# A change to a kernel

A Trainium2 kernel in Tile for eight cores. Each change is traced through the code before it is run; then its result is given, and at the end why.

## The inputs

From the reference program:

~~~python
kernel_name = 'mk_seq_preln_d1_jaxref_r8_8492e7'
~~~

The reference program's inputs, by name, type and shape, before any split over the cores:

~~~text
L0_attn_x: bfloat16 [2, 1024, 128]
L0_attn_h_filter: bfloat16 [4, 128]
L0_attn_g_filter: bfloat16 [4, 128]
L0_attn_h_synth: bfloat16 [4, 128]
L0_attn_g_synth: bfloat16 [4, 128]
L0_attn_norm_gamma: bfloat16 [128]
L0_attn_norm_beta: bfloat16 [128]
L0_ffn_gate_w: bfloat16 [16, 128]
L0_ffn_up_w: bfloat16 [16, 512, 128]
L0_ffn_up_b: bfloat16 [16, 512]
L0_ffn_gw: bfloat16 [16, 512, 128]
L0_ffn_gb: bfloat16 [16, 512]
L0_ffn_down_w: bfloat16 [16, 128, 512]
L0_ffn_down_b: bfloat16 [16, 128]
L0_ffn_sh_gate_w: bfloat16 [256, 128]
L0_ffn_sh_up_w: bfloat16 [256, 128]
L0_ffn_sh_down_w: bfloat16 [128, 256]
~~~

## The kernel

This version passes the check below. Parts that the changes do not touch are left out, as marked.

~~~python
import concourse.bass as bass
from concourse import mybir
F32 = mybir.dt.float32
F16 = mybir.dt.float16
BF16 = mybir.dt.bfloat16
I32 = mybir.dt.int32
ALU = mybir.AluOpType
ACT = mybir.ActivationFunctionType
G8 = [list(range(8))]
LN_EPS = 1e-5
ATT_EPS = 1e-6
CAP = 256
WARM = dict(wa=8, wb=0, wd=0, we=1, wf=2, wg=2, wi=6, wk=4, wl=1, ws0=1, ws1=5, ws2=4, wq=0, wp=1)
NPASS = 3
BIG = 4096
def input_shard_spec():
    e8 = ("core_a", "core_b", "hbm")
    return {
        "L0_attn_x": ("core_a", None, None),
        "L0_ffn_up_w": (e8, None, None),
        "L0_ffn_up_b": (e8, None),
        "L0_ffn_gw": (e8, None, None),
        "L0_ffn_gb": (e8, None),
        "L0_ffn_down_w": (e8, None, None),
        "L0_ffn_down_b": (e8, None),
    }
def kernel(tc, ins, outs):
    nc = tc.nc
    with tc.manual_schedule():
        _body(tc, nc, ins, outs[0])
def _body(tc, nc, ins, out):
    V, S, P, T = nc.vector, nc.scalar, nc.gpsimd, nc.tensor
    x = ins["L0_attn_x"]
    ds = bass.ds
# ... lines 35 to 38 left out
    ):
        def ct(shape, dt, name):
            return cp.tile(shape, dt, name=name)
        def wt(shape, dt, name):
            return wp.tile(shape, dt, name=name)
        def ps1(shape, name, dt=F32):
            return pp.tile(shape, dt, name=name, tag="one", bufs=4)
# ... lines 46 to 50 left out
        V.memset(dz[:], 0.0)
        def warm(key, full):
            n = full.shape[-1]
            for i in range(WARM.get(key, 0)):
                T.matmul(full, lhsT=dz[:, 0:128], rhs=dz[:, 0:n], start=True, stop=True)
# ... lines 56 to 88 left out
        nc.sync.dma_start(out=shd[:], in_=ins["L0_ffn_sh_down_w"][:, :])
        def iota(shape, pattern, name, dt=F32, base=0, cm=0):
            t_ = ct(shape, dt, name)
            P.iota(t_[:], pattern=pattern, base=base, channel_multiplier=cm, allow_small_or_imprecise_dtypes=True)
            return t_
        irow = iota([128, 128], [[1, 128]], "irow")
        pcol = iota([128, 1], [[0, 1]], "pcol", cm=1)
        pi = iota([128, 2], [[0, 2]], "pi", dt=I32, cm=1)
        i8 = iota([128, 16, 8], [[1, 16], [0, 8]], "i8")
        epst = ct([128, 3], F32, "epst")
        V.memset(epst[:, 0:1], LN_EPS)
        V.memset(epst[:, 1:2], 1e-12)
        V.memset(epst[:, 2:3], ATT_EPS / 256)
        idh = ct([128, 128], F16, "idh")
        idb = ct([128, 128], BF16, "idb")
        V.tensor_scalar(out=idb[:], in0=irow[:], scalar1=pcol[:], scalar2=None, op0=ALU.is_equal)
        V.tensor_scalar(out=idh[:], in0=irow[:], scalar1=pcol[:], scalar2=None, op0=ALU.is_equal)
        pi8 = ct([128, 4], I32, "pi8")
        for i, (a_, o_) in enumerate(((3, ALU.logical_shift_right), (63, ALU.bitwise_and), (31, ALU.bitwise_and), (5, ALU.logical_shift_right))):
            V.tensor_scalar(out=pi8[:, i:i + 1], in0=pi[:, 0:1], scalar1=a_, scalar2=None, op0=o_)
        pf8 = ct([128, 4], F32, "pf8")
        V.tensor_copy(pf8[:], pi8[:])
        brk = ct([128, 6], F32, "brk")
        cof = ct([128, 2, 6], F32, "cof")
        for i, (k_, c_, l_) in enumerate(((0, 4, 36), (4, -2, -2), (8, -1, -1), (24, 1, 1), (28, 2, 2), (-1, 0, -32))):
            V.memset(brk[:, i:i + 1], float(k_))
            V.memset(cof[:, 0, i:i + 1], c_ / 32)
            V.memset(cof[:, 1, i:i + 1], l_ / 32)
        bsum = wt([128, 3, 6], F32, "bsum")
        for i, o_ in enumerate((ALU.max, ALU.is_equal, ALU.is_lt)):
            V.scalar_tensor_tensor(out=bsum[:, i], in0=brk[:], scalar=pf8[:, 2:3], in1=cof[:, i // 2], op0=o_, op1=ALU.mult)
        tdd = ct([128, 3], F32, "tdd")
        V.tensor_reduce(out=tdd[:], in_=bsum[:], axis=mybir.AxisListType.X, op=ALU.add)
        V.tensor_scalar(out=tdd[:, 0:1], in0=tdd[:, 0:1], scalar1=-3.0, scalar2=None, op0=ALU.add)
        pid = nc.partition_id()
        q = pid % 4
        b4 = pid // 4
        e01 = ct([128, 2], F32, "e01")
        V.memset(e01[:, 0:1], 0.0)
        V.memset(e01[:, 1:2], 1.0)
        fac = ct([128, 4], F32, "fac")
        V.memset(fac[:], 1024.0 - CAP)
        V.memset(fac[:, 1:4:2], 2 * (1024.0 - CAP))
        tau2 = ct([128, 2], F32, "tau2")
        ktab = ct([128, 2], F32, "ktab")
        tabA = ct([128, 8], F32, "tabA")
        def search_tables():
            for i in range(2):
                V.scalar_tensor_tensor(out=tau2[:, i:i + 1], in0=pf8[:, 3:4], scalar=2.0, in1=tdd[:, 0:1], op0=(ALU.is_lt, ALU.is_ge)[i], op1=ALU.mult)
                V.tensor_scalar(out=ktab[:, i:i + 1], in0=pf8[:, 3:4], scalar1=-2.0 * i, scalar2=None, op0=ALU.add)
            es = wt([128, 2], F32, "es")
            V.tensor_scalar(out=es[:], in0=e01[:], scalar1=ktab[:, ds(pid % 2, 1)], scalar2=None, op0=ALU.is_equal)
            V.tensor_copy(tabA[:, 0:1], tdd[:, 2:3])
            V.tensor_copy(tabA[:, 1:2], tdd[:, 1:2])
            V.tensor_scalar(out=tabA[:, 2:3], in0=tdd[:, 1:2], scalar1=1.0 / 64, scalar2=None, op0=ALU.mult)
            V.scalar_tensor_tensor(out=tabA[:, 3:4], in0=tdd[:, 1:2], scalar=-1.0 / 64, in1=tdd[:, 2:3], op0=ALU.mult, op1=ALU.add)
            V.tensor_scalar(out=tabA[:, 4:6], in0=es[:], scalar1=tabA[:, 3:4], scalar2=None, op0=ALU.mult)
            V.tensor_scalar(out=tabA[:, 6:8], in0=es[:], scalar1=tabA[:, 2:3], scalar2=None, op0=ALU.mult)
        onesh = ct([128, 512], F16, "onesh")
        P.memset(onesh[:], 1.0)
        msk1 = ct([128, 520], F32, "msk1")
        P.memset(msk1[:], 1.0)
        P.memset(msk1[:, 0:3], 0.0)
        P.memset(msk1[:, 515:520], 0.0)
        msk2 = ct([1, 260], F16, "msk2")
        P.memset(msk2[:], 0.0)
        P.memset(msk2[:, 0:1], -30000.0)
# ... lines 156 to 166 left out
        P.memset(db[:], 0.0)
        nc.sync.dma_start(out=db[0:1, :], in_=ins["L0_ffn_down_b"][:, :].rearrange("e d -> (e d)").unsqueeze(0))
        hTa = ct([128, 8, 256], F16, "hTa")
        hNa = ct([128, 8, 256], F16, "hNa")
        eoa = [ct([128, 8, 128], F16, "eoa%d" % i) for i in range(4)]
        posd = nc.dram_tensor("posd", [8, 4, 128], F16, kind="Internal")
# ... lines 173 to 175 left out
        cntr = ct([128, 8, 1], F32, "cntr")
        xo = xt[:, ds(q, 1), :, :].rearrange("p a j c -> p (a j) c")
        xhq = xh[:, ds(q, 1), :].rearrange("p a c -> p (a c)")
        mkw = ct([128, 136], F32, "mkw")
        P.tensor_copy(mkw[:], msk1[:, ds(q * 128, 136)])
        mk2 = ct([128, 67], F32, "mk2")
        P.tensor_copy(mk2[:], msk3[:, ds(q * 64, 67)])
        st1 = wt([128, 3, 6], F32, "st1")
        for j in range(2):
# ... lines 185 to 189 left out
        V.bn_stats(out=st1[0:64, 2, :], in_=xhq)
        V.bn_aggr(out=mv1[0:64, 2, :], in_=st1[0:64, 2, :])
# ... lines 192 to 196 left out
        D = ct([128, 18, 128], F16, "D")
# ... lines 198 to 200 left out
        xnh = wt([64, 128], F16, "xnh")
        xps = ps1([128, 2, 128], "xps", F16)
        xhp = ps1([128, 64], "xhp", F16)
        for j in range(2):
            V.tensor_scalar(out=xn[:, j, :], in0=xo[:, j, :], scalar1=mv1[:, j, 0:1], scalar2=rs1[:, j:j + 1],
                            op0=ALU.subtract, op1=ALU.mult)
            T.transpose(xps[:, j, :], xn[:, j, :], idh[:])
        V.tensor_copy(fT[:, 0:8], fps[:])
        P.tensor_scalar(out=D[:, 3, :], in0=idh[:], scalar1=fT[:, 3:4], scalar2=None, op0=ALU.mult)
        V.tensor_scalar(out=xnh[:], in0=xhq, scalar1=mv1[0:64, 2, 0:1], scalar2=rs1[0:64, 2:3], op0=ALU.subtract, op1=ALU.mult)
        warm("wd", l1f[:])
        T.transpose(xhp[:], xnh[:], idh[0:64, 0:64])
        for i in range(3):
            V.tensor_scalar(out=D[:, i, :], in0=idh[:], scalar1=fT[:, i:i + 1], scalar2=None, op0=ALU.mult)
        xnT = ct([128, 276], F16, "xnT")
        S.copy(xnT[:, 8:264].rearrange("c (p j) -> c j p", j=2), xps[:])
        S.copy(xnT[:, 0:8], xhp[:, 0:8])
        S.copy(xnT[:, 264:275], xhp[:, 32:43])
        S.preload_act_table_set("natural_log_exp_and_others")
        DH = [D[:, k, :] for k in range(4)]
        DG = [D[:, 4 + k, :] for k in range(4)]
        DHS = [D[:, 8 + k, :] for k in range(5)]
        DGS = [D[:, 13 + k, :] for k in range(5)]
        fps2 = ps1([128, 8], "fpsb", BF16)
        T.transpose(fps2[:], fb[:], idb[0:8, 0:8])
        for k in range(4):
            T.matmul(l1p, lhsT=DH[k], rhs=xnT[:, ds(1 + k, 136, 2)], start=(k == 0), stop=(k == 3))
        V.tensor_copy(fT[:, 8:16], fps2[:])
        fS = ct([128, 2, 5], F32, "fS")
        f2 = fT[:, 8:16].rearrange("p (s k) -> p s k", s=2)
        V.tensor_tensor(out=fS[:, :, 3:5], in0=f2[:, :, 0:3:2], in1=f2[:, :, 1:4:2], op=ALU.add)
        V.tensor_tensor(out=fS[:, :, 1:2], in0=f2[:, :, 1:2], in1=f2[:, :, 2:3], op=ALU.add)
        V.tensor_copy(fS[:, :, 0:3:2], f2[:, :, 0:4:3])
        l1s = wt([128, 136], F16, "l1s")
        V.tensor_tensor(out=l1s[:], in0=l1p, in1=mkw[:], op=ALU.mult)
# ... lines 236 to 238 left out
        for k in range(4):
            T.matmul(ltN, lhsT=l1s[:, ds(2 + k, 64, 2)], rhs=DH[k], start=(k == 0), stop=(k == 3))
        for i in range(4, 8):
            V.tensor_scalar(out=D[:, i, :], in0=idh[:], scalar1=fT[:, i:i + 1], scalar2=None, op0=ALU.mult)
# ... lines 243 to 248 left out
        warm("wf", kvf[:])
        def mkD(i, eng):
            if eng is S:
                S.mul(D[:, 8 + i, :], idh[:], fS[:, i // 5, i % 5:i % 5 + 1])
            else:
                V.tensor_scalar(out=D[:, 8 + i, :], in0=idh[:], scalar1=fS[:, i // 5, i % 5:i % 5 + 1], scalar2=None, op0=ALU.mult)
# ... lines 255 to 261 left out
        V.scalar_tensor_tensor(out=qN[:], in0=exN[:], scalar=1.0, in1=reN[:], op0=ALU.min, op1=ALU.add)
        bmask = ct([128, 128], F32, "bmask")
        V.tensor_scalar(out=bmask[:], in0=i8[:].rearrange("p a b -> p (a b)"), scalar1=pf8[:, 0:1],
                        scalar2=1.0 / 256, op0=ALU.is_equal, op1=ALU.mult)
        T.matmul(kvp, lhsT=qN[:], rhs=vN[:, 0:129], start=True, stop=True)
        kvb = wt([128, 128], F32, "kvb")
        V.tensor_tensor(out=kvb[:], in0=kvp[:, 0:128], in1=bmask[:], op=ALU.mult)
        S.copy(kvc[:, 8:9], kvp[:, 128:129])
        V.tensor_reduce(out=kvc[:, 0:8], in_=kvb[:].rearrange("p (a b) -> p b a", b=8), axis=mybir.AxisListType.X, op=ALU.add)
        with (
            tc.collective(replica_groups=G8, shared_outs=[kva[:], cntr[:], hTa[:], hNa[:], eoa[0][:], eoa[1][:], eoa[2][:], eoa[3][:], posd, fall[:]], sems=12) as cc,
        ):
# ... lines 274 to 292 left out
            with tc.psum_pool(name="pw", bufs=1) as pw:
                gps = pw.tile([128, 32], BF16, name="gps", tag="w", bufs=2)
# ... lines 295 to 317 left out
                qT = wt([128, 67], F16, "qT")
                V.scalar_tensor_tensor(out=qT[:], in0=exT[:], scalar=1.0, in1=reT[:], op0=ALU.min, op1=ALU.add)
                for i in (8, 9, 5, 6):
                    mkD(i, S)
# ... lines 322 to 330 left out
                def wtrans(dst, srcs, name):
                    pt_ = pw.tile([128, 512], BF16, name=name, tag="w", bufs=2)
                    for i, s_ in enumerate(srcs):
                        T.transpose(pt_[:, 128 * i:128 * i + 128], s_, idb[:])
                    S.copy(dst, pt_[:, 0:128 * len(srcs)])
                S.activation(bnd[:], nps[:], ACT.Ln, scale=128 * 1.05, bias=epst[:, 1:2])
                S.activation(bnd[:], bnd[:], ACT.Exp, scale=0.5)
                gsb = ct([128, 18], F32, "gsb")
                V.tensor_copy(gsb[:, 2:18], gps[:, 16:32])
                wN = ct([128, 2], F16, "wN")
                V.tensor_copy(wN[:], gps[:, ds(pid * 2, 2)])
                wB4 = ct([128, 4, 4, 32], F16, "wB4")
                P.tensor_copy(wB4[:].rearrange("p b e k -> p (b e) k"), w16[:].unsqueeze(2).broadcast_to([128, 16, 32]))
                wB = ct([128, 128], F16, "wB")
                P.tensor_copy(wB[:].rearrange("p (e k) -> p e k", e=2), wN[:].unsqueeze(2).broadcast_to([128, 2, 64]))
                imh = ct([128, 2, 64], F32, "imh")
                P.iota(imh[:], pattern=[[1, 2], [0, 64]], base=0, channel_multiplier=0, allow_small_or_imprecise_dtypes=True)
                jrow = ct([128, 2, 64], F32, "jrow")
                P.iota(jrow[:], pattern=[[0, 2], [1, 64]], base=0, channel_multiplier=0, allow_small_or_imprecise_dtypes=True)
                cc.wait_inc(s_kv, 16, acquire=[kva[:]])
                kvs = wt([128, 9], F32, "kvs")
                V.tensor_reduce(out=kvs[:], in_=kva[:, ds(b4 * 4, 4), 0:9].rearrange("p r f -> p f r"), axis=mybir.AxisListType.X, op=ALU.add)
                zm = wt([128, 128], F16, "zm")
                V.tensor_scalar(out=zm[:], in0=bmask[:], scalar1=kvs[:, 8:9], scalar2=None, op0=ALU.mult)
                kvm = wt([128, 128], F16, "kvm")
                V.scalar_tensor_tensor(out=kvm[:].rearrange("p (a b) -> p a b", b=8), in0=bmask[:].rearrange("p (a b) -> p a b", b=8), scalar=256.0,
                                       in1=kvs[:, 0:8].unsqueeze(1).broadcast_to([128, 16, 8]), op0=ALU.mult, op1=ALU.mult)
                lo = [pw.tile([128, 128], F32, name="lo%d" % i, tag="lo%d" % i, bufs=1) for i in range(2)]
                taps1 = (((3, 0), (4, 1)), ((0, 0), (1, 1), (2, 2)))
                for par in range(2):
                    for i, (c, o) in enumerate(taps1[par]):
                        T.matmul(lw[par], lhsT=DGS[c], rhs=h2s[:, o:o + 65], start=(i == 0), stop=False)
                den = ps1([128, 67], "den")
                num = ps1([128, 67], "num")
                T.matmul(den[:], lhsT=zm[:], rhs=qT[:], start=True, stop=True)
                T.matmul(num[:], lhsT=kvm[:], rhs=qT[:], start=True, stop=True)
                for i in (3, 4, 0, 1, 2):
                    mkD(i, V)
                taps0 = (((0, 0), (1, 1), (2, 2)), ((3, 1), (4, 2)))
                for par in range(2):
                    T.matmul(lo[par][:], lhsT=xnT[:, ds(8 + par, 128, 2)], rhs=idh[:], start=True, stop=False)
                    for c, o in taps0[par]:
                        T.matmul(lo[par][:], lhsT=h1s[:, o:o + 128], rhs=DGS[c], start=False, stop=False)
                rd = wt([128, 67], F32, "rd")
                S.activation(rd[:], den[:], ACT.Ln, bias=epst[:, 2:3])
                S.activation(rd[:], rd[:], ACT.Exp, scale=-1.0)
                at = wt([128, 67], F16, "at")
                S.preload_act_table_set("abs_reciprocal_sqrt_and_small")
                wtrans(shT[:], [shg[:, 0, :], shg[:, 1, :], shu[:, 0, :], shu[:, 1, :]], "shp")
                V.tensor_tensor(out=at[:], in0=num[:], in1=rd[:], op=ALU.mult)
                thr4 = wt([128, 4], F32, "thr4")
                bd2 = bnd[:].rearrange("p (b h) -> p h b", h=2)
                search_tables()
                V.tensor_scalar(out=thr4[:], in0=bd2[:, 0], scalar1=tau2[:, 0:1], scalar2=None, op0=ALU.mult)
                V.scalar_tensor_tensor(out=thr4[:], in0=bd2[:, 1], scalar=tau2[:, 1:2], in1=thr4[:], op0=ALU.mult, op1=ALU.add)
                own = wt([128, 2], F32, "own")
                V.tensor_copy(own[:, 0:1], bnd[:, ds(pid, 1)])
                V.tensor_copy(own[:, 1:2], fac[:, ds(pid // 2, 1)])
                wtrans(shdT[:], [shd[:, 0:128], shd[:, 128:256]], "shdp")
                W0 = lambda: wtrans(gwT[:, 0, :], [gw[:, 0, t, :] for t in range(4)], "gwp0")
                W1 = lambda: wtrans(uwT[:, 0, :], [uw[:, 0, t, :] for t in range(4)], "uwp0")
                l1w = wt([128, 130], F16, "l1w")
                for par in range(2):
                    n_ = len(taps1[par])
                    for i, (c, o) in enumerate(taps1[par]):
                        T.matmul(lw[par], lhsT=DHS[c], rhs=at[:, o:o + 65], start=False, stop=(i == n_ - 1))
                    V.tensor_tensor(out=l1w[:].rearrange("c (i s) -> c s i", s=2)[:, par, :], in0=lw[par],
                                    in1=mkw[:, 2:132].rearrange("c (i s) -> c s i", s=2)[:, par, :], op=ALU.mult)
                for par in range(2):
                    n_ = len(taps0[par])
                    for i, (c, o) in enumerate(taps0[par]):
                        T.matmul(lo[par][:], lhsT=l1w[:, o:o + 128], rhs=DHS[c], start=False, stop=(i == n_ - 1))
                st2 = wt([128, 2, 6], F32, "st2")
                mv2 = wt([128, 2, 2], F32, "mv2")
# ... lines 405 to 431 left out
                for j in range(2):
                    V.tensor_scalar(out=h16[:, 128 * j:128 * j + 128], in0=x1[:, j, :], scalar1=mv3[:, j, 0:1], scalar2=rs3[:, j:j + 1],
                                    op0=ALU.subtract, op1=ALU.mult)
                    T.transpose(hps[j][:], h16[:, 128 * j:128 * j + 128], idh[:])
                S.copy(hT[:, 0:128], hps[0][:])
                V.tensor_copy(hT[:, 128:256], hps[1][:])
                cc.remote_dma_broadcast_einops(hTa[:], hT[:], remote_sem=s_hT, repeat="R p f -> S p R f")
            with tc.psum_pool(name="pl", bufs=1, reuse_waits="tile") as pl:
                def ps2(shape, name, dt=F32):
                    return pl.tile(shape, dt, name=name, tag="two", bufs=2)
# ... lines 442 to 446 left out
                for b in range(4):
                    T.matmul(lgL[b % 2][:, 256 * (b // 2):256 * (b // 2) + 256], lhsT=wB4[:, b].rearrange("p e k -> p (e k)"), rhs=hT[:], start=True, stop=True)
                for b in range(0, 4, 2):
                    c0 = 128 * b
                    V.tensor_scalar(out=jkD[:, c0:c0 + 256], in0=lgL[0][:, c0:c0 + 256], scalar1=thr4[:, b:b + 1], scalar2=-128.0, op0=ALU.is_lt, op1=ALU.add,
                                    accum_out=cn4[:, b:b + 1])
                    S.activation(jkA[:, c0:c0 + 256], lgL[1][:, c0:c0 + 256], ACT.Sign, scale=-1.0, bias=thr4[:, b + 1:b + 2], accum_out=cn4[:, b + 1:b + 2])
                V.tensor_copy(cn8[:].rearrange("p (b h) f -> p b (h f)", h=2), cn4[:].unsqueeze(2).broadcast_to([128, 4, 2]))
                cc.remote_dma_broadcast_einops(cntr[:], cn8[:], remote_sem=s_ct, rearrange="R p S f -> S p R f")
                S.preload_act_table_set("silu_and_others")
                cc.remote_dma_broadcast_einops(hNa[:], h16[:], remote_sem=s_hN, repeat="R p f -> S p R f")
                warm("wk", lgf[:])
                m1 = ct([128, 128], F16, "m1")
                V.tensor_scalar(out=m1[:], in0=imh[:].rearrange("p a b -> p (a b)"), scalar1=ktab[:, ds(pid % 2, 1)], scalar2=None, op0=ALU.is_equal)
                m2 = ct([128, 128], F16, "m2")
                V.scalar_tensor_tensor(out=m2[:], in0=jrow[:].rearrange("p a b -> p (a b)"), scalar=1.0 / 64, in1=m1[:], op0=ALU.mult, op1=ALU.mult)
                bhalf = ct([128, 128], F16, "bhalf")
                V.tensor_copy(bhalf[:].rearrange("p (e k) -> p e k", e=2), hm[:, :, 0:64])
                umat = ct([128, 128], F16, "umat")
                uimat = ct([128, 128], F16, "uimat")
                V.tensor_scalar(out=umat[:], in0=irow[:], scalar1=pcol[:], scalar2=None, op0=ALU.is_gt)
                V.tensor_scalar(out=uimat[:], in0=irow[:], scalar1=pcol[:], scalar2=None, op0=ALU.is_ge)
                ones_n = ct([128, 128], F16, "ones_n")
                P.memset(ones_n[:], -1.0)
                cbig = ct([128, 64], F16, "cbig")
                P.memset(cbig[:], BIG / 128)
                ibig = ct([128, 128], F16, "ibig")
                P.tensor_scalar(out=ibig[:], in0=idh[:], scalar1=-float(BIG), scalar2=None, op0=ALU.mult)
                ubig = ct([128, 128], F16, "ubig")
                P.tensor_tensor(out=ubig[:], in0=umat[:], in1=ibig[:], op=ALU.add)
                umat_n = ct([128, 128], F16, "umat_n")
                uimat_n = ct([128, 128], F16, "uimat_n")
                ubig_n = ct([128, 128], F16, "ubig_n")
                for dst_, src_ in ((umat_n, umat), (uimat_n, uimat), (ubig_n, ubig)):
                    P.tensor_scalar(out=dst_[:], in0=src_[:], scalar1=-1.0, scalar2=None, op0=ALU.mult)
                slot = ct([128, 2], F32, "slot")
                V.tensor_scalar(out=slot[:, 0:1], in0=pcol[:], scalar1=0.0, scalar2=None, op0=ALU.add)
                V.tensor_scalar(out=slot[:, 1:2], in0=pcol[:], scalar1=128.0, scalar2=None, op0=ALU.add)
                P.tensor_copy(itab4[:], itab[:].unsqueeze(2).broadcast_to([128, 256, 4]))
                cc.wait_inc(s_hT, 16, acquire=[hTa[:]])
                lgB = [ps2([128, 1024], "lgB%d" % i) for i in range(2)]
                for c in range(4):
                    T.matmul(lgB[c // 2][:, 512 * (c % 2):512 * (c % 2) + 512], lhsT=wB[:],
                             rhs=hTa[:, 2 * c:2 * c + 2, :].rearrange("p a b -> p (a b)"), start=True, stop=True)
                lgn = lgf[:, 0:32].rearrange("p (a b) -> p a b", b=2)
                lgs = wt([128, 2, 2, 8], F32, "lgs")
                lgc = wt([128, 2, 2, 2, 8], F32, "lgc")
                lgd = wt([128, 2, 2, 2, 8], F32, "lgd")
                thr = wt([128, NPASS], F32, "thr")
                cnt = wt([128, 2, NPASS], F32, "cnt")
                flg = wt([128, NPASS], F16, "flg")
                fl8 = wt([128, 8], F16, "fl8")
                csum = wt([128, 1], F32, "csum")
                sb = wt([128, 6], F32, "sb")
                cfl = wt([128, 2], F32, "cfl")
                ns = wt([128, 2, 2], F32, "ns")
                mk = wt([128, 2, 2, 2, 8], F16, "mk")
                nne = [None] * NPASS
                def wsp(i):
                    pt_ = ps1([128, 512], "wsp%d" % i, BF16)
                    for t in range(4):
                        T.transpose(pt_[:, 128 * t:128 * t + 128], uw[:, 1, t, :] if i == 0 else dw[:, i - 1, 128 * t:128 * t + 128], idb[:])
                    return pt_, (uwT[:, 1, :], dwT[:, 0, :], dwT[:, 1, :])[i]
                def count(i):
                    V.tensor_scalar(out=jkD[:], in0=lgB[0][:], scalar1=thr[:, i:i + 1], scalar2=CAP - 512.0 - 1024.0, op0=ALU.is_lt, op1=ALU.add,
                                    accum_out=cnt[:, 0, i:i + 1])
                    S.activation(jkA[:], lgB[1][:], ACT.Sign, scale=-1.0, bias=thr[:, i:i + 1], accum_out=cnt[:, 1, i:i + 1])
                def flags(i):
                    V.scalar_tensor_tensor(out=flg[:, i:i + 1], in0=cnt[:, 1, i:i + 1], scalar=-0.5, in1=cnt[:, 0, i:i + 1],
                                           op0=ALU.mult, op1=ALU.is_ge)
                    nn = None
                    if i + 1 < NPASS:
                        nnf = ps1([128, 512], "nn%d" % i)
                        nn = nnf[:, 0:1]
                        warm("ws%d" % i, nnf[:])
                        T.matmul(nn, lhsT=bhalf[:], rhs=flg[:, i:i + 1], start=True, stop=True)
                    nnef = ps1([128, 512], "nne%d" % i)
                    nne[i] = nnef[:, 0:2]
                    if i + 1 == NPASS:
                        warm("ws%d" % i, nnef[:])
                    for e in range(2):
                        T.matmul(nne[i][:, e:e + 1], lhsT=hm[:, e, :], rhs=flg[:, i:i + 1], start=True, stop=True)
                    return nn
                cc.wait_inc(s_ct, 16, acquire=[cntr[:]])
                V.tensor_reduce(out=csum[:], in_=cntr[:].rearrange("p r f -> p f r"), axis=mybir.AxisListType.X, op=ALU.add)
                V.scalar_tensor_tensor(out=fl8[:], in0=csum[:].broadcast_to([128, 8]), scalar=own[:, 1:2], in1=tabA[:], op0=ALU.is_le, op1=ALU.mult)
                nf = [ps1([128, 512], "nf%d" % i) for i in range(2)]
                warm("ws0", nf[0][:])
                T.matmul(nf[0][:, 0:1], lhsT=m1[:], rhs=fl8[:, 0:1], start=True, stop=False)
                T.matmul(nf[0][:, 0:1], lhsT=m2[:], rhs=fl8[:, 1:2], start=False, stop=True)
                T.matmul(nf[1][:, 0:1], lhsT=m1[:], rhs=fl8[:, 3:4], start=True, stop=False)
                T.matmul(nf[1][:, 0:1], lhsT=m2[:], rhs=fl8[:, 2:3], start=False, stop=True)
                T.matmul(nf[1][:, 1:2], lhsT=m1[:], rhs=fl8[:, 2:3], start=True, stop=True)
                T.matmul(nf[1][:, 2:6], lhsT=onesh[:, 0:128], rhs=fl8[:, 4:8], start=True, stop=True)
                V.tensor_scalar(out=thr[:, 1:2], in0=nf[0][:, 0:1], scalar1=own[:, 0:1], scalar2=None, op0=ALU.mult)
                count(1)
                for r in range(8):
                    for par in range(2):
                        T.matmul(lgn[:, 2 * r + par, :], lhsT=hTa[:, r, 128 * par:128 * par + 128], rhs=wN[:], start=True, stop=True)
                w0 = wsp(0)
                S.mul(sb[:], nf[1][:, 0:6], own[:, 0:1])
                S.copy(w0[1], w0[0][:])
                nn = flags(1)
                V.tensor_copy(lgs[:].rearrange("p a e r -> p r a e"), lgn.rearrange("p (r a) e -> p r a e", a=2))
                V.scalar_tensor_tensor(out=cfl[:], in0=sb[:, 4:6], scalar=-1.0 / 64, in1=sb[:, 2:4], op0=ALU.mult, op1=ALU.add)
                V.scalar_tensor_tensor(out=thr[:, 2:3], in0=nn, scalar=sb[:, 1:2], in1=sb[:, 0:1], op0=ALU.mult, op1=ALU.add)
                for i in range(2):
                    P.tensor_tensor(out=lgc[:, :, i], in0=lgs[:], in1=(sb[:, 2:4], cfl[:])[i].unsqueeze(1).unsqueeze(3).broadcast_to([128, 2, 2, 8]), op=ALU.subtract)
                count(2)
                for i in (1, 2):
                    wi = wsp(i)
                    S.copy(wi[1], wi[0][:])
                flags(2)
                def less(out_, in0, i, op):
                    V.tensor_tensor(out=out_[:].rearrange("p a h e r -> p (a h) e r"), in0=in0[:].rearrange("p a h e r -> p (a h) e r"),
                                    in1=ns[:, i].unsqueeze(1).unsqueeze(3).broadcast_to([128, 4, 2, 8]), op=op)
                V.tensor_tensor(out=ns[:, 0], in0=nne[1], in1=sb[:, 4:6], op=ALU.mult)
                less(lgd, lgc, 0, ALU.subtract)
                V.scalar_tensor_tensor(out=ns[:, 1], in0=nne[2], scalar=1.0 / 64, in1=sb[:, 4:6], op0=ALU.mult, op1=ALU.mult)
                less(mk, lgd, 1, ALU.is_ge)
                mkf = mk[:].rearrange("p a h e r -> p a (h e) r")
                V.tensor_tensor(out=zx[:, :, 1:9], in0=mk[:, 0].rearrange("p h e r -> p (h e) r"), in1=mk[:, 1].rearrange("p h e r -> p (h e) r"), op=ALU.add)
                xs = wt([128, 4, 9], F16, "xs")
                V.tensor_tensor_scan(out=xs[:].rearrange("p e k -> p (e k)"), data0=rmask[:].rearrange("p e k -> p (e k)"),
                                     data1=zx[:].rearrange("p e k -> p (e k)"), initial=0.0, op0=ALU.mult, op1=ALU.add)
                sgu = [ps1([128, 512], "sgu%d" % i) for i in range(2)]
                for i in range(2):
                    for t in range(2):
                        T.matmul(sgu[i][:, 256 * t:256 * t + 256], lhsT=shT[:, 256 * i + 128 * t:256 * i + 128 * t + 128], rhs=hT[:], start=True, stop=True)
                ssl = wt([128, 512], F16, "ssl")
                S.activation(ssl[:], sgu[0][:], ACT.Silu)
# ... lines 578 to 583 left out
                tie = [pps[:, 2:4, par, :] for par in range(2)]
                T.matmul(ppf[:, 0:64], lhsT=onesh[:, 0:128], rhs=cbig[:], start=True, stop=False)
                for par in range(2):
                    T.matmul(both[par], lhsT=ubig[:], rhs=mkf[:, par], start=False, stop=False)
                    T.matmul(both[par], lhsT=(umat, uimat)[par][:], rhs=mkf[:, 1 - par], start=False, stop=False)
                    T.matmul(tie[par], lhsT=ubig_n[:], rhs=mkf[:, par, 0:2], start=False, stop=False)
                    T.matmul(tie[par], lhsT=(umat_n, uimat_n)[par][:], rhs=mkf[:, 1 - par, 0:2], start=False, stop=False)
                for par in range(2):
                    T.matmul(tie[par], lhsT=ones_n[:], rhs=xs[:, 0:2, 0:8], start=False, stop=False)
                    T.matmul(tie[par], lhsT=onesh[:, 0:128], rhs=xs[:, 0:2, 8:9].broadcast_to([128, 2, 8]), start=False, stop=False)
                    T.matmul(both[par], lhsT=onesh[:, 0:128], rhs=xs[:, :, 0:8], start=False, stop=(par == 1))
                xgf = [ps1([128, 512], "xg0")]
# ... lines 596 to 605 left out
                cols = [[None] * 16, [None] * 16]
                def pool_cols(e, j0, n):
                    for j in range(j0, j0 + n):
                        pm1 = ct([128, 256], F16, "pm%d_%d" % (e, j))
                        P.tensor_scalar(out=pm1[:], in0=itab[:], scalar1=posf[:, e, j - 14:j - 13], scalar2=None, op0=ALU.is_equal)
                        cols[e][j] = pm1[:]
# ... lines 612 to 625 left out
            with tc.psum_pool(name="pg", bufs=1, reuse_waits="tile") as pg:
                cc.wait_inc(s_hN, 16, acquire=[hNa[:]])
                def onehots(e, j0, n):
                    pm = ct([128, 256, n], F16, "pm%d_%d" % (e, j0))
                    V.tensor_tensor(out=pm[:], in0=(itab2 if n == 2 else itab4)[:], in1=pose[:, e, j0:j0 + n].unsqueeze(1).broadcast_to([128, 256, n]), op=ALU.is_equal)
                    for j in range(n):
                        cols[e][j0 + j] = pm[:, :, j]
# ... lines 633 to 639 left out
                P.tensor_tensor(out=sac[:], in0=ssu[:], in1=ssl[:], op=ALU.mult)
                def gather(e, xg, js, last=15):
                    for j in js:
                        par, r = j // 8, j % 8
                        T.matmul(xg, lhsT=hNa[:, r, 128 * par:128 * par + 128], rhs=cols[e][j], start=(j == 0), stop=(j == last))
# ... lines 645 to 648 left out
                gu = [[], []]
                def score(e):
                    lsp = ps1([128, 2], "lsp%d" % e)
                    for h in range(2):
                        T.matmul(lsp[:, h:h + 1], lhsT=xin[e][:, 128 * h:128 * h + 128], rhs=wN[:, e:e + 1], start=True, stop=True)
                    S.activation(sc[e][:], lsp[:], ACT.Tanh, scale=0.5)
                    V.tensor_scalar(out=sc[e][:], in0=sc[e][:], scalar1=0.5, scalar2=0.5, op0=ALU.mult, op1=ALU.add)
                def gate_up(e):
                    for t2 in range(2):
                        for wT in (gwT, uwT):
                            g_ = pg.tile([128, 512], F32, name="gu%d%d" % (e, len(gu[e])), tag="g", bufs=4)
                            for i in range(2):
                                t = 2 * t2 + i
                                T.matmul(g_[:, 256 * i:256 * i + 256], lhsT=wT[:, e, 128 * t:128 * t + 128], rhs=xin[e][:], start=True, stop=True)
                            gu[e].append(g_)
                def act(e):
                    for t in range(4):
                        sl = wt([128, 256], F16, "sl%d%d" % (e, t))
                        c = slice(256 * (t % 2), 256 * (t % 2) + 256)
                        S.activation(sl[:], gu[e][2 * (t // 2)][:, c], ACT.Silu, bias=gsb[:, 2 + 4 * e + t:3 + 4 * e + t])
                        ac = wt([128, 256], F16, "ac%d%d" % (e, t))
                        V.scalar_tensor_tensor(out=ac[:], in0=gu[e][2 * (t // 2) + 1][:, c], scalar=gsb[:, 10 + 4 * e + t:11 + 4 * e + t],
                                               in1=sl[:], op0=ALU.add, op1=ALU.mult)
                        acts[e].append(ac)
                def down(e, mid=None):
                    ep = [ps1([128, 128], "ep%d%d" % (e, h)) for h in range(2)]
                    for h in range(2):
# ... lines 676 to 685 left out
                pt = ct([128, 2, 2, 8, 2, 128], F16, "pt")
                def tokrows(e, h):
                    V.tensor_scalar(out=pt[:, h, e].rearrange("p a b c -> p (a b c)"), in0=posB[:, e].rearrange("p a b c -> p (a b c)"),
                                    scalar1=slot[:, h:h + 1], scalar2=None, op0=ALU.is_equal)
# ... lines 690 to 705 left out
                fo = [wt([128, 128], BF16, "fo%d" % i) for i in range(2)]
                def combine(i, par, rs=range(8)):
                    e, h = i // 2, i % 2
                    for R in rs:
                        T.matmul(fin[par][:], lhsT=pt[:, h, e, R, par, :], rhs=eoa[i][:, R, :], start=False, stop=(i == 3 and R == 7))
                def arrived(i):
                    cc.wait_inc(s_eo[i], 16, acquire=[eoa[i][:]])
                for par in range(2):
# ... lines 714 to 743 left out
~~~

## The check

Each version is built for the chip and then run in the instruction-level simulator with its race detector on. The run must end, and the outputs must be finite and agree with the reference within bounds. A version can fail by a data race, a semaphore race, a deadlock, NaN or inf, wrong values, a read of memory that it has not written, or a refusal by the build. The simulator fills memory that was never written with NaN and refuses most reads of bytes that still belong to an earlier tile. Tile gives a tile its slot at its first write; tiles of one tag take their slots in the order in which the code first writes them, while other ready work may be reordered; a deadlock over slots is found when the kernel is built.

## Change 1, to the kernel above

~~~diff
--- before.py
+++ after.py
@@ -99,6 +99,9 @@
         V.memset(epst[:, 0:1], LN_EPS)
         V.memset(epst[:, 1:2], 1e-12)
         V.memset(epst[:, 2:3], ATT_EPS / 256)
+        pid = nc.partition_id()
+        q = pid % 4
+        b4 = pid // 4
         idh = ct([128, 128], F16, "idh")
         idb = ct([128, 128], BF16, "idb")
         V.tensor_scalar(out=idb[:], in0=irow[:], scalar1=pcol[:], scalar2=None, op0=ALU.is_equal)
@@ -108,42 +111,9 @@
             V.tensor_scalar(out=pi8[:, i:i + 1], in0=pi[:, 0:1], scalar1=a_, scalar2=None, op0=o_)
         pf8 = ct([128, 4], F32, "pf8")
         V.tensor_copy(pf8[:], pi8[:])
-        brk = ct([128, 6], F32, "brk")
-        cof = ct([128, 2, 6], F32, "cof")
-        for i, (k_, c_, l_) in enumerate(((0, 4, 36), (4, -2, -2), (8, -1, -1), (24, 1, 1), (28, 2, 2), (-1, 0, -32))):
-            V.memset(brk[:, i:i + 1], float(k_))
-            V.memset(cof[:, 0, i:i + 1], c_ / 32)
-            V.memset(cof[:, 1, i:i + 1], l_ / 32)
-        bsum = wt([128, 3, 6], F32, "bsum")
-        for i, o_ in enumerate((ALU.max, ALU.is_equal, ALU.is_lt)):
-            V.scalar_tensor_tensor(out=bsum[:, i], in0=brk[:], scalar=pf8[:, 2:3], in1=cof[:, i // 2], op0=o_, op1=ALU.mult)
-        tdd = ct([128, 3], F32, "tdd")
-        V.tensor_reduce(out=tdd[:], in_=bsum[:], axis=mybir.AxisListType.X, op=ALU.add)
-        V.tensor_scalar(out=tdd[:, 0:1], in0=tdd[:, 0:1], scalar1=-3.0, scalar2=None, op0=ALU.add)
-        pid = nc.partition_id()
-        q = pid % 4
-        b4 = pid // 4
-        e01 = ct([128, 2], F32, "e01")
-        V.memset(e01[:, 0:1], 0.0)
-        V.memset(e01[:, 1:2], 1.0)
         fac = ct([128, 4], F32, "fac")
         V.memset(fac[:], 1024.0 - CAP)
         V.memset(fac[:, 1:4:2], 2 * (1024.0 - CAP))
-        tau2 = ct([128, 2], F32, "tau2")
-        ktab = ct([128, 2], F32, "ktab")
-        tabA = ct([128, 8], F32, "tabA")
-        def search_tables():
-            for i in range(2):
-                V.scalar_tensor_tensor(out=tau2[:, i:i + 1], in0=pf8[:, 3:4], scalar=2.0, in1=tdd[:, 0:1], op0=(ALU.is_lt, ALU.is_ge)[i], op1=ALU.mult)
-                V.tensor_scalar(out=ktab[:, i:i + 1], in0=pf8[:, 3:4], scalar1=-2.0 * i, scalar2=None, op0=ALU.add)
-            es = wt([128, 2], F32, "es")
-            V.tensor_scalar(out=es[:], in0=e01[:], scalar1=ktab[:, ds(pid % 2, 1)], scalar2=None, op0=ALU.is_equal)
-            V.tensor_copy(tabA[:, 0:1], tdd[:, 2:3])
-            V.tensor_copy(tabA[:, 1:2], tdd[:, 1:2])
-            V.tensor_scalar(out=tabA[:, 2:3], in0=tdd[:, 1:2], scalar1=1.0 / 64, scalar2=None, op0=ALU.mult)
-            V.scalar_tensor_tensor(out=tabA[:, 3:4], in0=tdd[:, 1:2], scalar=-1.0 / 64, in1=tdd[:, 2:3], op0=ALU.mult, op1=ALU.add)
-            V.tensor_scalar(out=tabA[:, 4:6], in0=es[:], scalar1=tabA[:, 3:4], scalar2=None, op0=ALU.mult)
-            V.tensor_scalar(out=tabA[:, 6:8], in0=es[:], scalar1=tabA[:, 2:3], scalar2=None, op0=ALU.mult)
         onesh = ct([128, 512], F16, "onesh")
         P.memset(onesh[:], 1.0)
         msk1 = ct([128, 520], F32, "msk1")
@@ -207,6 +177,25 @@
             T.transpose(xps[:, j, :], xn[:, j, :], idh[:])
         V.tensor_copy(fT[:, 0:8], fps[:])
         P.tensor_scalar(out=D[:, 3, :], in0=idh[:], scalar1=fT[:, 3:4], scalar2=None, op0=ALU.mult)
+        def col(name, n=1):
+            return ct([128, n], F32, name)
+        def pts(out_, in_, a_, op0, b_=None, op1=None):
+            kw = {} if op1 is None else {"op1": op1}
+            P.tensor_scalar(out=out_, in0=in_, scalar1=a_, scalar2=b_, op0=op0, **kw)
+        def ptt(out_, a_, b_, op):
+            P.tensor_tensor(out=out_, in0=a_, in1=b_, op=op)
+        kk = pf8[:, 2:3]
+        i3 = iota([128, 3], [[1, 3]], "i3", base=-1)
+        k3, c3, tau3, dd, z3, lt2, tau2, ktab, es, tabA = [col(n_, w_) for n_, w_ in (
+            ("k3", 3), ("c3", 3), ("tau3", 3), ("dd", 3), ("z3", 3), ("lt2", 1), ("tau2", 2), ("ktab", 2), ("es", 2), ("tabA", 7))]
+        pts(k3[:], i3[:], kk, ALU.add)
+        pts(c3[:], k3[:], 8.0, ALU.max, 24.0, ALU.min)
+        pts(c3[:], c3[:], -1.0 / 16, ALU.mult, -0.5, ALU.add)
+        pts(tau3[:], k3[:], 3.0 / 32, ALU.mult)
+        ptt(tau3[:], tau3[:], c3[:], ALU.add)
+        pts(lt2[:], pf8[:, 3:4], 2.0, ALU.is_lt)
+        ptt(tau2[:, 0:1], lt2[:], tau3[:, 1:2], ALU.mult)
+        ptt(tau2[:, 1:2], tau3[:, 1:2], tau2[:, 0:1], ALU.subtract)
         V.tensor_scalar(out=xnh[:], in0=xhq, scalar1=mv1[0:64, 2, 0:1], scalar2=rs1[0:64, 2:3], op0=ALU.subtract, op1=ALU.mult)
         warm("wd", l1f[:])
         T.transpose(xhp[:], xnh[:], idh[0:64, 0:64])
@@ -343,10 +332,22 @@
                 P.tensor_copy(wB4[:].rearrange("p b e k -> p (b e) k"), w16[:].unsqueeze(2).broadcast_to([128, 16, 32]))
                 wB = ct([128, 128], F16, "wB")
                 P.tensor_copy(wB[:].rearrange("p (e k) -> p e k", e=2), wN[:].unsqueeze(2).broadcast_to([128, 2, 64]))
-                imh = ct([128, 2, 64], F32, "imh")
-                P.iota(imh[:], pattern=[[1, 2], [0, 64]], base=0, channel_multiplier=0, allow_small_or_imprecise_dtypes=True)
-                jrow = ct([128, 2, 64], F32, "jrow")
-                P.iota(jrow[:], pattern=[[0, 2], [1, 64]], base=0, channel_multiplier=0, allow_small_or_imprecise_dtypes=True)
+                imh = iota([128, 2, 64], [[1, 2], [0, 64]], "imh")
+                jrow = iota([128, 2, 64], [[0, 2], [1, 64]], "jrow")
+                e01 = iota([128, 2], [[1, 2]], "e01")
+                ptt(dd[:, 0:2], tau3[:, 1:3], tau3[:, 0:2], ALU.subtract)
+                ptt(dd[:, 2:3], dd[:, 1:2], dd[:, 0:1], ALU.subtract)
+                pts(z3[:, 0:1], kk, 0.0, ALU.is_equal)
+                pts(z3[:, 1:2], z3[:, 0:1], -35.0 / 32, ALU.mult)
+                pts(z3[:, 2:3], z3[:, 0:1], 3.0 / 32, ALU.mult)
+                ptt(tabA[:, 0:1], dd[:, 0:1], z3[:, 1:2], ALU.add)
+                ptt(tabA[:, 1:2], dd[:, 2:3], z3[:, 2:3], ALU.add)
+                pts(tabA[:, 2:3], tabA[:, 1:2], 1.0 / 64, ALU.mult)
+                for i in range(2):
+                    pts(ktab[:, i:i + 1], pf8[:, 3:4], -2.0 * i, ALU.add)
+                pts(es[:], e01[:], ktab[:, ds(pid % 2, 1)], ALU.is_equal)
+                pts(tabA[:, 3:5], es[:], tabA[:, 0:1], ALU.mult)
+                pts(tabA[:, 5:7], es[:], tabA[:, 2:3], ALU.mult)
                 cc.wait_inc(s_kv, 16, acquire=[kva[:]])
                 kvs = wt([128, 9], F32, "kvs")
                 V.tensor_reduce(out=kvs[:], in_=kva[:, ds(b4 * 4, 4), 0:9].rearrange("p r f -> p f r"), axis=mybir.AxisListType.X, op=ALU.add)
@@ -380,7 +381,6 @@
                 V.tensor_tensor(out=at[:], in0=num[:], in1=rd[:], op=ALU.mult)
                 thr4 = wt([128, 4], F32, "thr4")
                 bd2 = bnd[:].rearrange("p (b h) -> p h b", h=2)
-                search_tables()
                 V.tensor_scalar(out=thr4[:], in0=bd2[:, 0], scalar1=tau2[:, 0:1], scalar2=None, op0=ALU.mult)
                 V.scalar_tensor_tensor(out=thr4[:], in0=bd2[:, 1], scalar=tau2[:, 1:2], in1=thr4[:], op0=ALU.mult, op1=ALU.add)
                 own = wt([128, 2], F32, "own")
@@ -460,29 +460,14 @@
                 V.tensor_scalar(out=m1[:], in0=imh[:].rearrange("p a b -> p (a b)"), scalar1=ktab[:, ds(pid % 2, 1)], scalar2=None, op0=ALU.is_equal)
                 m2 = ct([128, 128], F16, "m2")
                 V.scalar_tensor_tensor(out=m2[:], in0=jrow[:].rearrange("p a b -> p (a b)"), scalar=1.0 / 64, in1=m1[:], op0=ALU.mult, op1=ALU.mult)
-                bhalf = ct([128, 128], F16, "bhalf")
-                V.tensor_copy(bhalf[:].rearrange("p (e k) -> p e k", e=2), hm[:, :, 0:64])
-                umat = ct([128, 128], F16, "umat")
-                uimat = ct([128, 128], F16, "uimat")
-                V.tensor_scalar(out=umat[:], in0=irow[:], scalar1=pcol[:], scalar2=None, op0=ALU.is_gt)
-                V.tensor_scalar(out=uimat[:], in0=irow[:], scalar1=pcol[:], scalar2=None, op0=ALU.is_ge)
+                m3 = ct([128, 128], F16, "m3")
+                V.tensor_tensor(out=m3[:], in0=m2[:], in1=m1[:], op=ALU.subtract)
                 ones_n = ct([128, 128], F16, "ones_n")
                 P.memset(ones_n[:], -1.0)
                 cbig = ct([128, 64], F16, "cbig")
                 P.memset(cbig[:], BIG / 128)
                 ibig = ct([128, 128], F16, "ibig")
                 P.tensor_scalar(out=ibig[:], in0=idh[:], scalar1=-float(BIG), scalar2=None, op0=ALU.mult)
-                ubig = ct([128, 128], F16, "ubig")
-                P.tensor_tensor(out=ubig[:], in0=umat[:], in1=ibig[:], op=ALU.add)
-                umat_n = ct([128, 128], F16, "umat_n")
-                uimat_n = ct([128, 128], F16, "uimat_n")
-                ubig_n = ct([128, 128], F16, "ubig_n")
-                for dst_, src_ in ((umat_n, umat), (uimat_n, uimat), (ubig_n, ubig)):
-                    P.tensor_scalar(out=dst_[:], in0=src_[:], scalar1=-1.0, scalar2=None, op0=ALU.mult)
-                slot = ct([128, 2], F32, "slot")
-                V.tensor_scalar(out=slot[:, 0:1], in0=pcol[:], scalar1=0.0, scalar2=None, op0=ALU.add)
-                V.tensor_scalar(out=slot[:, 1:2], in0=pcol[:], scalar1=128.0, scalar2=None, op0=ALU.add)
-                P.tensor_copy(itab4[:], itab[:].unsqueeze(2).broadcast_to([128, 256, 4]))
                 cc.wait_inc(s_hT, 16, acquire=[hTa[:]])
                 lgB = [ps2([128, 1024], "lgB%d" % i) for i in range(2)]
                 for c in range(4):
@@ -495,7 +480,7 @@
                 thr = wt([128, NPASS], F32, "thr")
                 cnt = wt([128, 2, NPASS], F32, "cnt")
                 flg = wt([128, NPASS], F16, "flg")
-                fl8 = wt([128, 8], F16, "fl8")
+                fl8 = wt([128, 7], F16, "fl8")
                 csum = wt([128, 1], F32, "csum")
                 sb = wt([128, 6], F32, "sb")
                 cfl = wt([128, 2], F32, "cfl")
@@ -529,15 +514,32 @@
                     return nn
                 cc.wait_inc(s_ct, 16, acquire=[cntr[:]])
                 V.tensor_reduce(out=csum[:], in_=cntr[:].rearrange("p r f -> p f r"), axis=mybir.AxisListType.X, op=ALU.add)
-                V.scalar_tensor_tensor(out=fl8[:], in0=csum[:].broadcast_to([128, 8]), scalar=own[:, 1:2], in1=tabA[:], op0=ALU.is_le, op1=ALU.mult)
+                V.scalar_tensor_tensor(out=fl8[:], in0=csum[:].broadcast_to([128, 7]), scalar=own[:, 1:2], in1=tabA[:], op0=ALU.is_le, op1=ALU.mult)
                 nf = [ps1([128, 512], "nf%d" % i) for i in range(2)]
                 warm("ws0", nf[0][:])
                 T.matmul(nf[0][:, 0:1], lhsT=m1[:], rhs=fl8[:, 0:1], start=True, stop=False)
                 T.matmul(nf[0][:, 0:1], lhsT=m2[:], rhs=fl8[:, 1:2], start=False, stop=True)
-                T.matmul(nf[1][:, 0:1], lhsT=m1[:], rhs=fl8[:, 3:4], start=True, stop=False)
-                T.matmul(nf[1][:, 0:1], lhsT=m2[:], rhs=fl8[:, 2:3], start=False, stop=True)
+                T.matmul(nf[1][:, 0:1], lhsT=m1[:], rhs=fl8[:, 0:1], start=True, stop=False)
+                T.matmul(nf[1][:, 0:1], lhsT=m3[:], rhs=fl8[:, 2:3], start=False, stop=True)
                 T.matmul(nf[1][:, 1:2], lhsT=m1[:], rhs=fl8[:, 2:3], start=True, stop=True)
-                T.matmul(nf[1][:, 2:6], lhsT=onesh[:, 0:128], rhs=fl8[:, 4:8], start=True, stop=True)
+                T.matmul(nf[1][:, 2:6], lhsT=onesh[:, 0:128], rhs=fl8[:, 3:7], start=True, stop=True)
+                bhalf = ct([128, 128], F16, "bhalf")
+                V.tensor_copy(bhalf[:].rearrange("p (e k) -> p e k", e=2), hm[:, :, 0:64])
+                umat = ct([128, 128], F16, "umat")
+                uimat = ct([128, 128], F16, "uimat")
+                V.tensor_scalar(out=umat[:], in0=irow[:], scalar1=pcol[:], scalar2=None, op0=ALU.is_gt)
+                V.tensor_scalar(out=uimat[:], in0=irow[:], scalar1=pcol[:], scalar2=None, op0=ALU.is_ge)
+                ubig = ct([128, 128], F16, "ubig")
+                P.tensor_tensor(out=ubig[:], in0=umat[:], in1=ibig[:], op=ALU.add)
+                umat_n = ct([128, 128], F16, "umat_n")
+                uimat_n = ct([128, 128], F16, "uimat_n")
+                ubig_n = ct([128, 128], F16, "ubig_n")
+                for dst_, src_ in ((umat_n, umat), (uimat_n, uimat), (ubig_n, ubig)):
+                    P.tensor_scalar(out=dst_[:], in0=src_[:], scalar1=-1.0, scalar2=None, op0=ALU.mult)
+                slot = ct([128, 2], F32, "slot")
+                P.tensor_scalar(out=slot[:, 0:1], in0=pcol[:], scalar1=0.0, scalar2=None, op0=ALU.add)
+                P.tensor_scalar(out=slot[:, 1:2], in0=pcol[:], scalar1=128.0, scalar2=None, op0=ALU.add)
+                P.tensor_copy(itab4[:], itab[:].unsqueeze(2).broadcast_to([128, 256, 4]))
                 V.tensor_scalar(out=thr[:, 1:2], in0=nf[0][:, 0:1], scalar1=own[:, 0:1], scalar2=None, op0=ALU.mult)
                 count(1)
                 for r in range(8):
@@ -560,7 +562,7 @@
                 def less(out_, in0, i, op):
                     V.tensor_tensor(out=out_[:].rearrange("p a h e r -> p (a h) e r"), in0=in0[:].rearrange("p a h e r -> p (a h) e r"),
                                     in1=ns[:, i].unsqueeze(1).unsqueeze(3).broadcast_to([128, 4, 2, 8]), op=op)
-                V.tensor_tensor(out=ns[:, 0], in0=nne[1], in1=sb[:, 4:6], op=ALU.mult)
+                V.scalar_tensor_tensor(out=ns[:, 0], in0=nne[1], scalar=-1.0, in1=sb[:, 4:6], op0=ALU.add, op1=ALU.mult)
                 less(lgd, lgc, 0, ALU.subtract)
                 V.scalar_tensor_tensor(out=ns[:, 1], in0=nne[2], scalar=1.0 / 64, in1=sb[:, 4:6], op0=ALU.mult, op1=ALU.mult)
                 less(mk, lgd, 1, ALU.is_ge)
~~~

### Trace

1. Hunks, in order.
   - (a) `pid`, `q`, `b4` move up beside `epst`.
   - (b) `brk`, `cof`, `bsum`, `tdd`, `e01`, the old `tau2`/`ktab`/`tabA` and `search_tables` go.
   - (c) After the GpSimd write of `D[:, 3]`: helpers `col`, `pts`, `ptt`; tile `i3`; ten small tiles; `tau3` and `tau2` built on GpSimd.
   - (d) `imh` and `jrow` go through `iota`; `e01`, `dd`, `z3`, `tabA` [128,7], `ktab`, `es` built on GpSimd.
   - (e) The call `search_tables()` goes.
   - (f) `m3` is added; `bhalf`, `umat`, `uimat`, `ubig`, the negated copies, `slot` and `itab4` leave this place.
   - (g) `fl8` becomes [128,7].
   - (h) The `nf[1]` matmuls take new columns and `m3`; the moved block lands after them, with `slot` now on GpSimd.
   - (i) `ns[:, 0]` becomes `(nne[1] - 1) * sb[:, 4:6]`.

2. Hunk (a). `q` is first used in a printed line at `xo = xt[:, ds(q, 1), ...]`, and `b4` at `kvs`; both stand after the new place. An earlier definition cannot starve a reader.

3. Does the new `tau` agree with the old one? Old `tdd[:, 0]` is (4max(0,k) - 2max(4,k) - max(8,k) + max(24,k) + 2max(28,k))/32 - 3, where k = `pf8[:, 2:3]` = p & 31. At k=0 this is 64/32 - 3 = -1; at k=4, -0.5; at k=8, -0.25; at k=16, 96/32 - 3 = 0; at k=24, 0.25; at k=31, 0.875. The new one is 3k/32 - clamp(k,8,24)/16 - 0.5. At k=0 it is -1; at k=4, -0.625; at k=8, -0.25; at k=16, 1.5 - 1 - 0.5 = 0; at k=24, 0.25; at k=31, 0.90625. So the grid differs below 8 and above 24 and equals the old one on 8..24. Whether this hurts depends on the refinement tables.

4. Old refinement: `tdd[:, 2]` at k is tau(k) - tau(k-1) (at k=0, tau(0) = -1), and `tdd[:, 1]` is the change in bin width. Flags are set for k = 0..m, so the sums telescope to tau(m) and width(m). New: `i3` holds -1, 0, 1, so `tau3` holds tau at k-1, k, k+1.
   - k=0: `dd` = 3/32, 3/32, 0; `z3` = 1, -35/32, 3/32; `tabA[:, 0]` = -1 and `tabA[:, 1]` = 3/32. Both start the sums correctly.
   - k=8: `dd0` = 3/32, `dd1` = 1/32, so the change is -2/32.
   - k=16: 1/32, 1/32, 0.
   - k=24: 1/32, 3/32, so +2/32.
   - k=31: difference 3/32 and change 0; lower edge 0.90625 plus 3/32 is 1.0.

   The tables are consistent with their own grid. All values are dyadic, so fp16 `fl8` holds them exactly.

5. Does a coarser outer bin lose precision in the result? Outer bins are at most 3/32 wide, where the old grid had 4/32 at k<4 and 2/32 or 1/32 further in. `bnd` is exp(0.5 ln(128·1.05·norm + 1e-12)). If `nps` holds squared weight norms, that is about 11.6 weight norms, and a top-eighth threshold of normalised tokens lies near tau 0.1, in the unchanged centre. The writer of `nps` is left out, so this scale is an inference. Even outside the centre, the window after two further 64-way passes is 3/32/4096 of the bound, narrower than the old widest bin. A coarser-window concern does not become wrong values by itself.

6. `fl8` columns: 0 = A (edge), 1 = B (width), 2 = B/64, 3:5 = es·A, 5:7 = es·B/64. `nf[0]` = m1·A + m2·B = lo + w·j/64, as before. Old `nf[1][:, 0]` was m1·(A - B/64) + m2·B/64. New is m1·A + (m2 - m1)·B/64, the same sum. Column 1 is w/64 both times. Columns 2:6 now give lo (old: lo - w/64) and w/64.

7. The shift in columns 2:4 reaches `lgc`, through `sb[:, 2:4]` and `cfl`. Old offset: lo - w/64 + nne·w/64. New: lo + (nne - 1)·w/64 from hunk (i). With nne = 1 both give lo; with 64 both give lo + 63w/64. `cfl` is lower by w/4096 relative to `sb[:, 2:4]` in both, so the tie window keeps its two edges. `thr[:, 2:3]` reads `sb[:, 0:2]`, whose formula step 6 showed equal. Only float rounding can differ.

8. PSUM: `nf[1]` groups run one after another in one bank. The Trainium skill's PSUM page says a starting matmul clears written bits over the whole bank but not the data. Column 0 is finished before column 1 starts, and 2:6 follow; nothing accumulates afterwards. Slices sum to 7 columns, `3:7` ending exactly at the edge. `fl8[:, 3:7]` starts at byte 6, a multiple of 2.

9. `tau2`: `lt2` is 1 where p>>5 < 2. `tau2[:, 0]` = lt2·tau and `tau2[:, 1]` = tau - that, which equals the old is_lt and is_ge pair. Writes in hunk (c) precede the `thr4` read by VectorE.

10. `ktab`: written for both columns in hunk (d) before `es` reads `ktab[:, ds(pid % 2, 1)]` and before `m1`. `es` columns compare `e01` values 0 and 1 as the old memsets did. `z3[:, 0:1]` is written before columns 1 and 2 read it; `tabA[:, 0:3]` before 3:7. No byte of `tabA` is left unwritten.

11. Legality on GpSimd. All operands are SBUF tiles; `pf8`, `i3` and `e01` are none of them PSUM. Pointer scalars are [128,1] F32. A pointer scalar with a dynamic offset on GpSimd is new; dynamic offsets on that engine already appear in `P.tensor_copy(mkw[:], msk1[:, ds(q * 128, 136)])`, and pointer scalars in `D[:, 3]`. `pts` passes `op1` only when given, with `scalar2=None` otherwise. On VectorE, hunk (i) has one PSUM tensor, `nne[1]`, with `sb` in SBUF, within the one-PSUM-input rule.

12. GpSimd neighbours: each new instruction often reads its predecessor's output. The GPSIMD page of the Trainium skill warns that consecutive instructions do not synchronise the Q7 cores when a different core wrote the partitions. Here every read is of the same partition, hence the same core, and Tile tracks the tile accesses. VectorE reads of `tau2`, `ktab`, `tabA` are cross-engine dependencies Tile orders.

13. Does the moved block deadlock? GpSimd's `ubig` now waits for `umat`, which VectorE runs after `fl8`, hence after the `s_ct` arrival. The counts that feed `s_ct` come from `cn4`, sent before this block, and none of its producers reads a moved tile. The later GpSimd `lgc` needs `lgs` and `sb`, neither dependent on GpSimd's queue tail beyond finished tables. No cycle closes.

14. Moved readers: `bhalf` is first read in `flags(1)`, after its new place. `umat`, `ubig_n` and the like are read in the `both`/`tie` matmuls, further on. `ibig` is written before `ubig`. `slot` is read in `tokrows`, `itab4` in `onehots`, both later.

15. Space: `m3` adds 256 bytes a partition, plus small tiles, against the removed small ones. Growth is a few hundred bytes; the total cannot be formed. Tag `one` keeps its first-write order, as no first write of a `ps1` tile was added or moved.

16. Weighing: no certain fault was found. The riskiest new access is the GpSimd read of `ktab[:, ds(pid % 2, 1)]`; the loop `pts(ktab[:, i:i + 1], ...)` just above fills both columns. The riskiest arithmetic is the one-step shift of the edge, closed by `scalar=-1.0` in `ns[:, 0]`. The forecast is a pass; the residue is space and an unseen builder check.

Verdict before the run: it passes the check (chance of passing: 85 in 100).

### Result

The version passed the check.

## Why change 1 passed

A near version read memory that it had not written, or went out of bounds:

~~~text
concourse.bass_interp.WorkerFailure: Worker process crashed during simulation: 3 (exit code 1), 4 (exit code 1), 5 (exit code 1), 6 (exit code 1), 7 (exit code 1), 8 (exit code 1)
Worker 3 raised RuntimeError: Attempt to read data for sbuf tensor tabA_255 (id: 66) accessed memory that's partially uninitialized
(The other workers' errors are in this exception's `raised`, and on stderr.)
~~~

From that version to this one:

~~~diff
--- before.py
+++ after.py
@@ -188,5 +188,5 @@
         i3 = iota([128, 3], [[1, 3]], "i3", base=-1)
         k3, c3, tau3, dd, z3, lt2, tau2, ktab, es, tabA = [col(n_, w_) for n_, w_ in (
-            ("k3", 3), ("c3", 3), ("tau3", 3), ("dd", 3), ("z3", 3), ("lt2", 1), ("tau2", 2), ("ktab", 2), ("es", 2), ("tabA", 8))]
+            ("k3", 3), ("c3", 3), ("tau3", 3), ("dd", 3), ("z3", 3), ("lt2", 1), ("tau2", 2), ("ktab", 2), ("es", 2), ("tabA", 7))]
         pts(k3[:], i3[:], kk, ALU.add)
         pts(c3[:], k3[:], 8.0, ALU.max, 24.0, ALU.min)
@@ -347,6 +347,6 @@
                     pts(ktab[:, i:i + 1], pf8[:, 3:4], -2.0 * i, ALU.add)
                 pts(es[:], e01[:], ktab[:, ds(pid % 2, 1)], ALU.is_equal)
-                pts(tabA[:, 4:6], es[:], tabA[:, 0:1], ALU.mult)
-                pts(tabA[:, 6:8], es[:], tabA[:, 2:3], ALU.mult)
+                pts(tabA[:, 3:5], es[:], tabA[:, 0:1], ALU.mult)
+                pts(tabA[:, 5:7], es[:], tabA[:, 2:3], ALU.mult)
                 cc.wait_inc(s_kv, 16, acquire=[kva[:]])
                 kvs = wt([128, 9], F32, "kvs")
@@ -481,5 +481,5 @@
                 cnt = wt([128, 2, NPASS], F32, "cnt")
                 flg = wt([128, NPASS], F16, "flg")
-                fl8 = wt([128, 8], F16, "fl8")
+                fl8 = wt([128, 7], F16, "fl8")
                 csum = wt([128, 1], F32, "csum")
                 sb = wt([128, 6], F32, "sb")
@@ -515,5 +515,5 @@
                 cc.wait_inc(s_ct, 16, acquire=[cntr[:]])
                 V.tensor_reduce(out=csum[:], in_=cntr[:].rearrange("p r f -> p f r"), axis=mybir.AxisListType.X, op=ALU.add)
-                V.scalar_tensor_tensor(out=fl8[:], in0=csum[:].broadcast_to([128, 8]), scalar=own[:, 1:2], in1=tabA[:], op0=ALU.is_le, op1=ALU.mult)
+                V.scalar_tensor_tensor(out=fl8[:], in0=csum[:].broadcast_to([128, 7]), scalar=own[:, 1:2], in1=tabA[:], op0=ALU.is_le, op1=ALU.mult)
                 nf = [ps1([128, 512], "nf%d" % i) for i in range(2)]
                 warm("ws0", nf[0][:])
@@ -523,5 +523,5 @@
                 T.matmul(nf[1][:, 0:1], lhsT=m3[:], rhs=fl8[:, 2:3], start=False, stop=True)
                 T.matmul(nf[1][:, 1:2], lhsT=m1[:], rhs=fl8[:, 2:3], start=True, stop=True)
-                T.matmul(nf[1][:, 2:6], lhsT=onesh[:, 0:128], rhs=fl8[:, 4:8], start=True, stop=True)
+                T.matmul(nf[1][:, 2:6], lhsT=onesh[:, 0:128], rhs=fl8[:, 3:7], start=True, stop=True)
                 bhalf = ct([128, 128], F16, "bhalf")
                 V.tensor_copy(bhalf[:].rearrange("p (e k) -> p e k", e=2), hm[:, :, 0:64])
~~~

The place most easily broken is `tabA`. The old code filled eight columns, column 3 holding edge minus B/64. The new code drops that column, yet one VectorE instruction still reads all of `tabA[:]` into `fl8`. In this version every column is written first: `tabA[:, 0:1]`, `1:2` and `2:3`, then `pts(tabA[:, 3:5], ...)` and `pts(tabA[:, 5:7], ...)`. The tile is seven wide, and `broadcast_to([128, 7])` and `fl8[:, 3:7]` follow.

The near version kept `("tabA", 8)` with writes to `4:6` and `6:8`, so column 3 had no writer. Its message says a read of `tabA_255` found memory "partially uninitialized". It names no instruction; of the printed reads of `tabA`, only the `fl8` line, which takes the whole tile, reaches column 3. The rule, that no byte of `tabA` may be read unwritten by this VectorE instruction, comes from the check and the message. In the kernel before the change, the `tabA[:, 3:4]` write in `search_tables` protected the same full read.

In the near version no matmul takes `fl8[:, 3:4]`, so on a chip the stray value would reach no result (not run).

The values hold because the lower edge, now lo rather than lo - w/64, is balanced by `scalar=-1.0` in `ns[:, 0]`.

The trace in hindsight. The forecast was right. Step 10 decided it: "No byte of `tabA` is left unwritten" recounts as 1+1+1+2+2 = 7 columns, the tile's width; step 6 carries the same columns to the matmuls. Step 3's "the grid differs below 8" is false at k=0, where both grids give -1, as its own numbers show; they differ at 1 to 7. Steps 4, 6 and 7 recompute correctly. Step 5 rested on the left-out writer of `nps`, and step 15 on a total that cannot be formed; the pass settles the values on the check's inputs and the space. It also settles, for build and simulator only, step 11's pointer scalar with a dynamic offset on GpSimd.

To carry over. When a change drops one column of a table that a later instruction reads whole, check that the tile width, every write slice, the broadcast width and the consumers' slices were renumbered together, so that no column of the full read lacks a writer.
